# Rebalancing the expert-FFN hidden split, weight splits, row-loading order and setup work across the engines

A Trainium2 kernel in raw Bass, reviewed for correctness before it was run.

## The reference

~~~python
import numpy as np
import jax
import jax.numpy as jnp
def _softmax(x, axis=-1):
    return jax.nn.softmax(x, axis=axis)
def _gelu(x):
    return jax.nn.gelu(x, approximate=True)
def _silu(x):
    return jax.nn.silu(x)
def _sigmoid(x):
    return jax.nn.sigmoid(x)
def _layernorm(x, axis=-1, eps=1e-05):
    m = jnp.mean(x, axis=axis, keepdims=True)
    v = jnp.var(x, axis=axis, keepdims=True)
    return (x - m) / jnp.sqrt(v + eps)
def _scatter_add(tgt, idx, src, axis=0):
    return tgt.at[idx].add(src)
def _segment_sum(src, seg, n):
    return jax.ops.segment_sum(src, seg, n)
kernel_name = 'mk_adj_ffn_d1_adj_r2_63a4e3'
def setup_inputs(seed: int=0):
    np.random.seed(seed)
    _w = jnp.asarray
    def _rec_inputs():
        import jax
        import jax.numpy as jnp
        _gk = jax.random.key(seed)
        x = -0.000929 + 1 * jax.random.normal(jax.random.fold_in(_gk, 1), (16, 512, 256), jnp.float32)
        _w = (1.0 + jnp.arange(512, dtype=jnp.float32)) ** (-0.5)
        _w = _w / _w.mean()
        _pij = jnp.clip(0.0078125 * _w[:, None] * _w[None, :], 0.0, 1.0)
        _a = jax.random.uniform(jax.random.fold_in(_gk, 2), (512, 512)) < _pij
        adj = _a.astype(jnp.int32)
        return (x, adj)
    x, adj = _rec_inputs()
    def _L0_gnn_setup():
        import jax, jax.numpy as jnp
        import numpy as np
        B, K, DIN, DOUT = (32, 64, 256, 256)
        key = jax.random.key(seed)
        k1, k2, k3, k4 = jax.random.split(key, 4)
        x = jax.random.normal(k1, (B, K, DIN), dtype=jnp.float32)
        adj = jax.random.randint(k2, (K, K), 0, 2, dtype=jnp.int32)
        W = jax.random.normal(k3, (DOUT, 2 * DIN), dtype=jnp.float32) * 0.02
        b = jax.random.normal(k4, (DOUT,), dtype=jnp.float32) * 0.02
        return {'x': x, 'adj': adj, 'W': W, 'b': b}
    _L0_gnn_all = _L0_gnn_setup()
    _L0_gnn_in = {k: v for k, v in _L0_gnn_all.items() if k in ('W', 'b')}
    del _L0_gnn_all
    def _L0_ffn_setup():
        import jax, jax.numpy as jnp
        import numpy as np
        B, N, D, E = (8, 4096, 256, 8)
        H = 2 * D
        key = jax.random.key(seed)
        ks = jax.random.split(key, 7)
        s = 0.02
        return {'x': jax.random.normal(ks[0], (B, N, D), dtype=jnp.float32), 'W1': jax.random.normal(ks[1], (E, D, H), dtype=jnp.float32) * s, 'b1': jnp.zeros((E, H), dtype=jnp.float32), 'W2': jax.random.normal(ks[2], (E, H, D), dtype=jnp.float32) * s, 'b2': jnp.zeros((E, D), dtype=jnp.float32), 'Wg': jax.random.normal(ks[3], (D, E), dtype=jnp.float32) * s, 'bg': jnp.zeros((E,), dtype=jnp.float32)}
    _L0_ffn_all = _L0_ffn_setup()
    _L0_ffn_in = {k: v for k, v in _L0_ffn_all.items() if k in ('W1', 'b1', 'W2', 'b2', 'Wg', 'bg')}
    del _L0_ffn_all
    return {'x': x, 'adj': adj, 'L0_gnn_W': _L0_gnn_in['W'], 'L0_gnn_b': _L0_gnn_in['b'], 'L0_ffn_W1': _L0_ffn_in['W1'], 'L0_ffn_b1': _L0_ffn_in['b1'], 'L0_ffn_W2': _L0_ffn_in['W2'], 'L0_ffn_b2': _L0_ffn_in['b2'], 'L0_ffn_Wg': _L0_ffn_in['Wg'], 'L0_ffn_bg': _L0_ffn_in['bg']}
def reference(x, adj, L0_gnn_W, L0_gnn_b, L0_ffn_W1, L0_ffn_b1, L0_ffn_W2, L0_ffn_b2, L0_ffn_Wg, L0_ffn_bg):
    import jax
    import jax.numpy as jnp
    def _L0_gnn_ref(x, adj, W, b):
        import jax, jax.numpy as jnp
        import numpy as np
        B, K, DIN, DOUT = (32, 64, 256, 256)
        Din = x.shape[-1]
        Wi, Wj = (W[:, :Din], W[:, Din:])
        mi = jnp.einsum('bkd,od->bko', x, Wi)
        mj = jnp.einsum('bkd,od->bko', x, Wj)
        a = adj.astype(x.dtype)
        deg = a.sum(axis=1)
        out = deg[None, :, None] * (mi + b) + jnp.einsum('ij,bjo->bio', a, mj)
        return out
    def _L0_ffn_ref(x, W1, b1, W2, b2, Wg, bg):
        import jax, jax.numpy as jnp
        import numpy as np
        B, N, D, E = (8, 4096, 256, 8)
        H = 2 * D
        Bs, Ns, Ds = x.shape
        xf = x.reshape(Bs * Ns, Ds)
        logits = xf @ Wg + bg
        idx = jnp.argmax(logits, axis=-1)
        out = jnp.zeros_like(xf)
        num_experts = W1.shape[0]
        for e in range(num_experts):
            h = jax.nn.relu(xf @ W1[e] + b1[e])
            y = h @ W2[e] + b2[e]
            out = jnp.where((idx == e)[:, None], y, out)
        return out.reshape(Bs, Ns, Ds)
    x = x + _L0_gnn_ref(_layernorm(x, axis=-1), adj, L0_gnn_W, L0_gnn_b)
    x = x + _L0_ffn_ref(_layernorm(x, axis=-1), L0_ffn_W1, L0_ffn_b1, L0_ffn_W2, L0_ffn_b2, L0_ffn_Wg, L0_ffn_bg)
    return x
_drawn_inputs = setup_inputs
def setup_inputs(seed=0):
    import zlib
    import numpy as np
    out = dict(_drawn_inputs(seed))
    spreads = {'L0_ffn_b1': (0.0, 0.565), 'L0_ffn_b2': (0.0, 0.1), 'L0_ffn_bg': (0.0, 0.1)}
    factors = {}
    for name, (base, spread) in spreads.items():
        noise = np.random.default_rng([zlib.crc32(name.encode()), seed]).standard_normal(out[name].shape)
        drawn = base * np.exp(spread * noise) if base else spread * noise
        out[name] = jnp.asarray(drawn.astype(out[name].dtype))
    for name, factor in factors.items():
        out[name] = (out[name] * factor).astype(out[name].dtype)
    return out
~~~

## The kernel before

This version passed the check below.

Parts that the change does not touch are left out, as marked.

~~~python
from contextlib import ExitStack
import concourse.bass as bass
from concourse import mybir
F32 = mybir.dt.float32
F32R = mybir.dt.float32r
BF16 = mybir.dt.bfloat16
I32 = mybir.dt.int32
U32 = mybir.dt.uint32
ALU = mybir.AluOpType
ACT = mybir.ActivationFunctionType
AX_X = mybir.AxisListType.X
P = 128
EPS = 1e-5
PAD = 4
TILE = 256
RING = 8
QUARTERS = 4
NO_TOKEN = 1 << 20
EXACT = 4096.0
def moe_gnn_kernel(nc, x, adj, gnn_w, gnn_b, w1, b1, w2, b2, wg, bg, out):
    B, S, D = x.shape
    E, _, H = w1.shape
    T = B * S
    NT = S // P
    KD = D // P
    KH = H // P
    TH = TILE // P
    CAP = T + TILE
    ROW = D + PAD
    HALF = NT // 2
    W1N, W2N = KD * H, KH * D
    QN = (W1N + W2N) // QUARTERS
    assert S == 512 and KD == 2 and KH == 4 and NT == 4 and B % 2 == 0 and B >= 8
    rows = nc.dram_tensor("expert_rows", (E * CAP, ROW), F32, kind="Internal").ap()
    out_rows = out.rearrange("b s d -> (b s) d")
    with ExitStack() as ctx:
        def sb(name, shape, dt=F32):
            return ctx.enter_context(nc.sbuf_tensor(name, shape, dt))
        def ps(name, shape):
            return ctx.enter_context(nc.psum_tensor(name, shape, F32))
        def sem(name):
            return ctx.enter_context(nc.semaphore(name))
        agg_ps = [ps(f"agg_ps{d}", [P, 2, S]) for d in range(KD)]
        fin_ps = ps("fin_ps", [P, NT, D])
        tr_ps = ps("tr_ps", [P, S])
        misc_ps = ps("misc_ps", [P, S])
        h_ps = [agg_ps[0][:, 0, 0:TILE], agg_ps[0][:, 1, 0:TILE], agg_ps[1][:, 0, 0:TILE], agg_ps[1][:, 1, 0:TILE]]
        y_ps = [fin_ps[:, 0, :], fin_ps[:, 2, :]]
        th_ps, tl_ps = tr_ps, misc_ps
        logit_ps = misc_ps[:, 0:NT * E]
        rank_ps = misc_ps[:, 64:64 + NT * E]
        total_ps = misc_ps[:, 128:128 + E]
        adjt_ps = [fin_ps[:, 0:HALF, :].rearrange("p t d -> p (t d)"), fin_ps[:, HALF:, :].rearrange("p t d -> p (t d)"),
                   tr_ps[:], misc_ps[:]]
        gwt_ps = agg_ps[1][:].rearrange("p w (c d) -> p (w c) d", d=D)
        b1t_ps = agg_ps[0][:, 0, 0:E * KH]
        big_ps = agg_ps[0][0:1, 1, 0:1]
        ident = sb("ident", [P, P])
        ident_r = sb("ident_r", [P, P], F32R)
        ones_b = sb("ones_b", [P, P], BF16)
# ... lines 61 to 161 left out
        CONSTS = 9
        SMALL = 4
# ... lines 164 to 203 left out
        s_slot = sem("slot_steps")
        s_sc = [sem(f"rows_scattered{i}") for i in range(2)]
        s_total = sem("totals")
        s_table = sem("table_steps")
        TABLE = 6
        s_base = sem("tiles_before_steps")
        s_fill = sem("filling_stored")
        s_raw = [sem(f"expert_weights_loaded{i}") for i in range(2)]
        s_ewh, s_ewl = sem("expert_weights_high"), sem("expert_weights_low")
        s_rt = sem("row_tile_loaded")
        s_bn3, s_mv3, s_ve3 = sem("bn3"), sem("mean_var3"), sem("eps_and_minus_mean3")
        s_rs3, s_sh3 = sem("inverse_std3"), sem("shift3")
        s_zn, s_znh, s_znl = sem("zn_written"), sem("zn_high"), sem("zn_low")
        s_zt = sem("zn_transposed")
        s_zth, s_ztl = sem("zn_transposed_high"), sem("zn_transposed_low")
        s_h = sem("hidden_chunks")
        s_hr, s_hh = sem("relu_chunks"), sem("hidden_high")
        s_hl, s_hl3 = sem("hidden_low"), sem("hidden_low_of_the_last_chunk")
        s_free = sem("ring_tiles_read")
        s_tok = sem("tokens_copied")
        s_yp = sem("output_products")
        s_y = sem("y_written")
        s_out = sem("output_scattered")
        s_passed = sem("waits_passed")
        def hold(engine):
            engine.sem_inc(s_passed, 1)
        def flat(a):
            return a.rearrange("p t e -> p (t e)")
        def nth_of_parity(b, parity, amount):
            return (b - parity) * (amount // 2) + amount
        def first(s):
            return isinstance(s, int) and s == 0
        def reused(b):
            return not isinstance(b, int) or b >= 2
        def later(b):
            return not isinstance(b, int) or b >= 1
        def stages(step, engine):
            first, last = 5, B - 3
            for s in range(-1, first):
                step(s, s % 2, lambda off, s=s: 0 <= s + off < B)
            with engine.Fori(0, (last - first) // 2) as pair:
                for u in range(2):
                    step(2 * pair + (first + u), (first + u) % 2, lambda off: True)
# ... lines 247 to 250 left out
        def _(sp):
            sp.dma_start(xin[0][:], x[0].rearrange("(t p) d -> p t d", p=P)).then_inc(s_x[0], 16)
            for h in range(2):
                sp.dma_start(adj_i[:, h * HALF:(h + 1) * HALF, :],
                             adj[h * HALF * P:(h + 1) * HALF * P].rearrange("(t p) s -> p t s", p=P)).then_inc(s_adj[h], 16)
            sp.dma_start(gw_n[:], gnn_w.rearrange("(o p) n -> p o n", p=P)).then_inc(s_gw, 16)
            sp.dma_start(xin[1][:], x[1].rearrange("(t p) d -> p t d", p=P)).then_inc(s_x[1], 16)
# ... lines 258 to 261 left out
            def load_expert(e, i):
                sp.dma_start(stage[:, i, 0:W1N].rearrange("p (k n) -> p k n", k=KD),
                             w1[e].rearrange("(k p) n -> p k n", p=P)).then_inc(s_raw[i], 16)
                sp.dma_start(stage[:, i, W1N:].rearrange("p (k n) -> p k n", k=KH),
                             w2[e].rearrange("(k p) n -> p k n", p=P)).then_inc(s_raw[i], 16)
            sp.wait_ge(s_adjt, 1)
            sp.wait_ge(s_big, 2)
            sp.wait_ge(s_deg, 1)
            for i in range(2):
                load_expert(i, i)
            with sp.Fori(1, B // 2) as pair:
                for parity in range(2):
                    b = 2 * pair + parity
                    sp.wait_ge(s_xb, 2 * (b - 1))
                    hold(sp)
                    sp.wait_ge(s_xn, NT * (b - 1))
                    hold(sp)
                    sp.dma_start(xin[parity][:], x[b].rearrange("(t p) d -> p t d", p=P)).then_inc(s_x[parity], 16)
            def fill_behind(e):
                end = sp.value_load(table_i[0:1, 3, bass.ds(e, 1)], min_val=0, max_val=E * CAP - TILE)
                sp.dma_start(rows[bass.ds(end, TILE), :].rearrange("(t p) n -> p t n", p=P),
                             filling[:]).then_inc(s_fill, 16)
            sp.wait_ge(s_table, 2)
            sp.wait_ge(s_const, CONSTS)
            fill_behind(0)
            sp.wait_ge(s_table, TABLE)
            for i in range(2):
                sp.wait_ge(s_sc[i], 16 * NT * B // 2)
            def load_tile(g, row):
                sp.wait_ge(s_free, 2 * g + 2)
                hold(sp)
                sp.wait_ge(s_rt, 16 * (g + 1))
                hold(sp)
                sp.dma_start(rt[:, bass.ds(g % RING, 1), :, :].rearrange("p a t n -> p (a t) n"),
                             rows[bass.ds(row, TILE), :].rearrange("(t p) n -> p t n", p=P)).then_inc(s_rt, 16)
            sp.sem_inc(s_rt, 16)
            with sp.Fori(0, E // 2) as pair:
                for i in range(2):
                    e = 2 * pair + i
                    tiles = sp.value_load(table_i[0:1, 1, bass.ds(e, 1)], min_val=1, max_val=T // TILE)
                    base = sp.value_load(table_i[0:1, 2, bass.ds(e, 1)], min_val=0, max_val=T // TILE + E)
                    sp.wait_ge(s_fill, 16 * (e + 1))
                    hold(sp)
                    with sp.If(e < E - 1):
                        fill_behind((e + 1) % E)
                    with sp.Fori(0, tiles) as n:
                        g = base + n
                        load_tile(g, e * CAP + n * TILE)
                    with sp.If(e < E - 2):
                        sp.wait_ge(s_ewl, QUARTERS * (e + 1))
                        hold(sp)
                        load_expert((e + 2) % E, i)
            total = sp.value_load(table_i[0:1, 2, E - 1:E], min_val=0, max_val=T // TILE + E) + sp.value_load(
                table_i[0:1, 1, E - 1:E], min_val=1, max_val=T // TILE)
            for n in range(3):
                load_tile(total + n, 0)
            sp.wait_ge(s_rt, 16 * (total + 4))
            hold(sp)
            sp.wait_ge(s_out, 16 * TH * (total + 1))
            hold(sp)
        @block.tensor
        def _(pe):
            pe.wait_ge(s_ident, 1)
            for t in range(NT):
                pe.wait_ge(s_adjf[t // HALF], t % HALF + 1)
                for j in range(NT):
                    m = pe.transpose(adjt_ps[j][:, t * P:(t + 1) * P], adj_f[:, t, j * P:(j + 1) * P], ident[:])
            m.then_inc(s_adjt, 1)
            pe.wait_ge(s_gw, 16)
            for c in range(2 * KD):
                for o in range(KD):
                    m = pe.transpose(gwt_ps[:, c, o * P:(o + 1) * P], gw_n[:, o, c * P:(c + 1) * P], ident[:])
            m.then_inc(s_gwt, 1)
            pe.wait_ge(s_small, 16 * SMALL)
            pe.transpose(b1t_ps, b1_n[:], ident[0:E * KH, 0:E * KH]).then_inc(s_b1t, 1)
            pe.wait_ge(s_big, 3)
            pe.wait_ge(s_ones, 1)
# ... lines 339 to 380 left out
            def step(s, p, has):
# ... lines 382 to 408 left out
                for t in range(NT):
                    if has(-1):
# ... lines 411 to 415 left out
                        if t % HALF == 0 and later(b):
                            pe.wait_ge(s_x1, 2 * b - 1 + t // HALF)
                        weight_products(q, t)
                    if has(-2) and t < 2:
# ... lines 420 to 452 left out
            def ffn(g, i):
# ... lines 454 to 463 left out
                for c in range(KH):
                    if c < KH - 1:
                        pe.wait_ge(s_hl, (KH - 1) * g + c + 1)
                    else:
                        transpose_rows(g + 1)
# ... lines 469 to 477 left out
            with pe.Fori(0, E // 2) as pair:
                for i in range(2):
                    e = 2 * pair + i
                    tiles = pe.value_load(table_i[0:1, 1, bass.ds(e, 1)], min_val=1, max_val=T // TILE)
                    base = pe.value_load(table_i[0:1, 2, bass.ds(e, 1)], min_val=0, max_val=T // TILE + E)
                    pe.wait_ge(s_ewl, QUARTERS * (e + 1))
                    hold(pe)
                    with pe.Fori(0, tiles) as n:
                        ffn(base + n, i)
        @block.scalar
        def _(act):
# ... lines 489 to 493 left out
            for t in range(HALF):
                act.wait_ge(s_adj[0], 16)
                act.activation(adj_f[:, t, :], adj_i[:, t, :], ACT.Copy, accum_out=deg[:, t:t + 1]).then_inc(s_adjf[0], 1)
            def setup():
                for j in range(HALF):
                    act.wait_ge(s_adjt, 1)
                    act.activation(adj_h[:, j, :], adjt_ps[j], ACT.Copy).then_inc(s_adjh, 1)
                act.wait_ge(s_degf, NT)
                act.activation(deg_h[:], deg_f[:], ACT.Copy).then_inc(s_degh, 1)
                act.wait_ge(s_b1t, 1)
                act.activation(b1_t[:], b1t_ps, ACT.Copy).then_inc(s_b1, 1)
                act.wait_ge(s_gwt, 1)
                act.activation(gw_h[:], gwt_ps, ACT.Copy).then_inc(s_gwh, 1)
                act.wait_ge(s_ident, 1)
                act.activation(ident_r[:], ident[:], ACT.Copy).then_inc(s_ident_r, 1)
            def step(s, p, has):
                q = 1 - p
                if first(s):
                    setup()
                if has(1):
# ... lines 514 to 518 left out
                    for t in range(NT):
                        act.activation(xn[:, t, :], xin[q][:, t, :], ACT.Identity, scale=rs1[:, t:t + 1],
                                       bias=sh1[:, t:t + 1]).then_inc(s_xn, 1)
                    act.wait_ge(s_xn, NT * (b + 1))
                    if reused(b):
# ... lines 524 to 530 left out
                if has(-2):
                    b = s - 2
                    act.wait_ge(s_sh2, b + 1)
                    for h in range(2):
# ... lines 535 to 538 left out
                        for t in range(h * HALF, (h + 1) * HALF):
                            act.activation(xm[:, t, :], x1[p][:, t, 0:D], ACT.Identity, scale=rs2[:, t:t + 1],
                                           bias=sh2[:, t:t + 1]).then_inc(s_xm, 1)
                        act.wait_ge(s_xm, NT * b + HALF * (h + 1))
                        if later(b):
                            act.wait_ge(s_tr, 2 * b)
# ... lines 545 to 556 left out
            act.wait_ge(s_table, TABLE)
            def split_quarter(e, i, k, tiles_done):
                act.wait_ge(s_raw[i], nth_of_parity(e, i, 32))
                if tiles_done is None:
                    act.wait_ge(s_fin, NT * B)
                else:
                    act.wait_ge(s_y, TH * (tiles_done + 1))
                act.activation(ew_h[i][:, bass.ds(k % QUARTERS * QN, QN)], stage[:, i, bass.ds(k % QUARTERS * QN, QN)], ACT.Copy).then_inc(s_ewh, 1)
            def normalise(g):
                act.wait_ge(s_sh3, g + 1)
# ... lines 567 to 569 left out
                for t in range(TH):
                    act.activation(zn[:, t, :], rt[:, bass.ds(g % RING, 1), t, 0:D].rearrange("p a d -> p (a d)"), ACT.Identity, scale=rs3[:, t:t + 1],
                                   bias=sh3[:, t:t + 1]).then_inc(s_zn, 1)
            def high_rows(g):
                act.wait_ge(s_zn, TH * (g + 1))
# ... lines 575 to 577 left out
            def copy_transposed(g):
                act.wait_ge(s_zt, g + 1)
                act.activation(zt_h[:].rearrange("p k n -> p (k n)"), th_ps[:], ACT.Copy).then_inc(s_zth, 1)
            for k in range(QUARTERS):
                split_quarter(0, 0, k, None)
            normalise(0)
            high_rows(0)
            normalise(1)
            copy_transposed(0)
            high_rows(1)
            with act.Fori(0, E // 2) as pair:
                for i in range(2):
                    e = 2 * pair + i
                    tiles = act.value_load(table_i[0:1, 1, bass.ds(e, 1)], min_val=1, max_val=T // TILE)
                    base = act.value_load(table_i[0:1, 2, bass.ds(e, 1)], min_val=0, max_val=T // TILE + E)
                    with act.Fori(0, tiles) as n:
                        g = base + n
                        for c in range(KH):
                            act.wait_ge(s_h, KH * g + c + 1)
                            act.activation(hr[:, c, :], h_ps[c], ACT.Relu,
                                           bias=b1_t[:, bass.ds(e * KH + c, 1)]).then_inc(s_hr, 1)
                        normalise(g + 2)
                        with act.If(n + QUARTERS * (e // (E - 1)) < QUARTERS):
                            split_quarter(e + 1, 1 - i, n, base)
                        copy_transposed(g + 1)
                        high_rows(g + 2)
                    for k in range(1, QUARTERS):
                        with act.If(tiles + QUARTERS * (e // (E - 1)) <= k):
                            split_quarter(e + 1, 1 - i, k, base)
        @block.vector
        def _(dve):
            def low_adjacency():
                for j in range(NT):
                    dve.wait_ge(s_adjh, NT)
                    dve.tensor_tensor(adj_l[:, j, :], adjt_ps[j], adj_h[:, j, :].bitcast(F32), ALU.subtract).then_inc(s_adjl, 1)
                dve.wait_ge(s_degh, 1)
                dve.wait_ge(s_degf, NT)
                dve.tensor_tensor(deg_l[:], deg_f[:], deg_h[:].bitcast(F32), ALU.subtract).then_inc(s_degl, 1)
            def sum_of_sizes(h):
                dve.wait_ge(s_adj[h], 16)
                dve.tensor_reduce(big[:, h:h + 1], adj_i[:, h * HALF:(h + 1) * HALF, :].rearrange("p t s -> p (t s)").bitcast(U32),
                                  AX_X, ALU.add).then_inc(s_big, 1)
            def statistics1(b, p):
                dve.wait_ge(s_x[p], nth_of_parity(b, p, 16))
                if later(b):
# ... lines 623 to 631 left out
                if later(b):
                    dve.wait_ge(s_sh1, b)
                dve.tensor_scalar(ve1[:], mv1[:, :, 1], EPS, None, ALU.add).then_inc(s_ve1, 1)
                dve.tensor_scalar(nm1[:], mv1[:, :, 0], -1.0, None, ALU.mult).then_inc(s_ve1, 1)
            def low_aggregate(s, p, d):
                dve.wait_ge(s_agh, 2 * s + d + 1)
                dve.tensor_tensor(ag[p][1][:, d], agg_ps[d][:], ag[p][0][:, d].bitcast(F32),
                                  ALU.subtract).then_inc(s_agl, 1)
            def add_x1(b, q, h):
                ts = slice(h * HALF, (h + 1) * HALF)
                dve.wait_ge(s_fin, NT * b + HALF * (h + 1))
                dve.tensor_tensor(x1[q][:, ts, 0:D], fin_ps[:, ts, :], xb[q][:, ts, :], ALU.add).then_inc(s_x1, 1)
                dve.wait_ge(s_x1, 2 * b + h + 1)
            def choose(b, p):
# ... lines 646 to 656 left out
                dve.wait_ge(s_gate, g + 3)
                dve.tensor_tensor(score[:], score[:], order[:], ALU.mult).then_inc(s_gate, 1)
                dve.wait_ge(s_gate, g + 4)
                dve.tensor_reduce(best[:], score[:], AX_X, ALU.max).then_inc(s_gate, 1)
# ... lines 661 to 667 left out
            def step(s, p, has):
# ... lines 669 to 671 left out
                if has(-3):
# ... lines 673 to 677 left out
                    dve.wait_ge(s_slot, 4 * b + 1)
                    dve.tensor_tensor(place[:], place[:], chosen[q][:], ALU.mult).then_inc(s_slot, 1)
                    dve.wait_ge(s_slot, 4 * b + 2)
                    dve.tensor_reduce(slot[:], place[:], AX_X, ALU.add).then_inc(s_slot, 1)
                    dve.wait_ge(s_slot, 4 * b + 3)
                    if reused(b):
                        dve.wait_ge(s_sc[q], nth_of_parity(b - 2, q, 16 * NT))
                    dve.tensor_copy(slot_i[q][:], slot[:]).then_inc(s_slot, 1)
                if has(0):
                    if reused(s):
                        dve.wait_ge(s_fin, NT * (s - 1))
                    low_aggregate(s, p, 0)
                if has(-2):
                    b = s - 2
                    for h in range(2):
                        ts = slice(h * HALF, (h + 1) * HALF)
                        dve.wait_ge(s_xmh, 2 * b + h + 1)
                        if later(b):
                            dve.wait_ge(s_tr, 2 * b)
                        dve.tensor_tensor(xm_l[:, ts, :], xm[:, ts, :], xm_h[:, ts, :].bitcast(F32),
                                          ALU.subtract).then_inc(s_xml, 1)
                if has(2):
                    statistics1(s + 2, p)
                if has(0):
                    low_aggregate(s, p, 1)
                if has(-1):
                    b = s - 1
                    dve.wait_ge(s_xb, 2 * (b + 1))
                    if reused(b):
                        dve.wait_ge(s_sc[q], nth_of_parity(b - 2, q, 16 * NT))
                        dve.wait_ge(s_xm, NT * (b - 1))
                    add_x1(b, q, 0)
                    if later(b):
                        dve.wait_ge(s_mv2, NT * b)
                    for t in range(HALF):
                        dve.bn_stats(st2[:, t, :], x1[q][:, t, 0:D]).then_inc(s_bn2, 1)
                if has(-2):
# ... lines 715 to 724 left out
                if has(-1):
                    dve.bn_stats(st2[:, HALF, :], x1[q][:, HALF, 0:D]).then_inc(s_bn2, 1)
                if has(-2):
                    b = s - 2
# ... lines 729 to 732 left out
                if has(-1):
                    b = s - 1
                    for t in range(HALF + 1, NT):
                        dve.bn_stats(st2[:, t, :], x1[q][:, t, 0:D]).then_inc(s_bn2, 1)
                    dve.wait_ge(s_bn2, NT * (b + 1))
# ... lines 738 to 743 left out
                    if later(b):
                        dve.wait_ge(s_sh2, b)
                    dve.tensor_scalar(ve2[:], mv2[:, :, 1], EPS, None, ALU.add).then_inc(s_ve2, 1)
                    dve.tensor_scalar(nm2[:], mv2[:, :, 0], -1.0, None, ALU.mult).then_inc(s_ve2, 1)
                    dve.tensor_copy(x1[q][:, :, D:D + 1].bitcast(I32),
                                    token_no[:, bass.ds(b * NT, NT)].unsqueeze(2)).then_inc(s_no, 1)
            statistics1(0, 0)
            sum_of_sizes(0)
            dve.wait_ge(s_adj[1], 16)
            for t in range(HALF, NT):
                dve.tensor_copy(adj_f[:, t, :], adj_i[:, t, :]).then_inc(s_adjf[1], 1)
            dve.wait_ge(s_adjf[1], HALF)
            dve.tensor_reduce(deg[:, HALF:], adj_f[:, HALF:, :], AX_X, ALU.add).then_inc(s_deg, 1)
            sum_of_sizes(1)
            dve.wait_ge(s_big, 2)
            dve.tensor_scalar(big[:, 2:3], big[:, 0:1], big[:, 1:2], EXACT, ALU.add, ALU.is_gt).then_inc(s_big, 1)
            for j in range(HALF, NT):
                dve.wait_ge(s_adjt, 1)
                dve.tensor_copy(adj_h[:, j, :], adjt_ps[j]).then_inc(s_adjh, 1)
            dve.wait_ge(s_bigp, 1)
            dve.tensor_copy(big_i[:], big_ps).then_inc(s_bigi, 1)
            dve.wait_ge(s_gwh, 1)
            dve.tensor_tensor(gw_l[:], gwt_ps, gw_h[:].bitcast(F32), ALU.subtract).then_inc(s_gwl, 1)
            dve.wait_ge(s_small, 16 * SMALL)
            dve.wait_ge(s_adjf[0], HALF)
            dve.wait_ge(s_deg, 1)
            for t in range(NT):
                dve.tensor_scalar(deg_b[:, t, :], gb[:], deg[:, t:t + 1], None, ALU.mult).then_inc(s_degb, 1)
            dve.wait_ge(s_const, CONSTS)
            stages(step, dve)
            dve.wait_ge(s_total, 1)
            dve.tensor_copy(table_i[:, 0, :], total_ps).then_inc(s_table, 1)
            dve.tensor_tensor(table_i[:, 3, :], total_ps, region[:, 0, :], ALU.add).then_inc(s_table, 1)
            dve.wait_ge(s_table, 2)
            dve.tensor_scalar(table_i[:, 2, :], table_i[:, 0, :], 1.0, 0.0, ALU.subtract, ALU.max).then_inc(s_table, 1)
            dve.wait_ge(s_table, 3)
            shift = TILE.bit_length() - 1
            dve.tensor_scalar(table_i[:, 1, :], table_i[:, 2, :], shift, None, ALU.logical_shift_right).then_inc(s_table, 1)
            dve.wait_ge(s_table, 4)
            dve.tensor_scalar(table_i[:, 1, :], table_i[:, 1, :], 1.0, None, ALU.add).then_inc(s_table, 1)
            dve.wait_ge(s_table, 5)
            dve.tensor_copy(table_f[:, 0, :], table_i[:, 1, :]).then_inc(s_base, 1)
            dve.wait_ge(s_base, 1)
            dve.tensor_tensor(tiles_earlier[:], earlier[:], table_f[:, 0:1, :].to_broadcast([P, E, E]), ALU.mult).then_inc(s_base, 1)
            dve.wait_ge(s_base, 2)
            dve.tensor_reduce(table_f[:, 1, :], tiles_earlier[:], AX_X, ALU.add).then_inc(s_base, 1)
            dve.wait_ge(s_base, 3)
            dve.tensor_copy(table_i[:, 2, :], table_f[:, 1, :]).then_inc(s_table, 1)
            dve.wait_ge(s_table, TABLE)
            def split_quarter(e, i, k):
                dve.wait_ge(s_ewh, QUARTERS * e + k + 1)
                dve.tensor_tensor(ew_l[i][:, bass.ds(k % QUARTERS * QN, QN)], stage[:, i, bass.ds(k % QUARTERS * QN, QN)],
                                  ew_h[i][:, bass.ds(k % QUARTERS * QN, QN)].bitcast(F32), ALU.subtract).then_inc(s_ewl, 1)
            def statistics3(g):
                dve.wait_ge(s_rt, 16 * (g + 2))
                if later(g):
                    dve.wait_ge(s_mv3, TH * g)
                for t in range(TH):
                    dve.bn_stats(st3[:, t, :], rt[:, bass.ds(g % RING, 1), t, 0:D].rearrange("p a d -> p (a d)")).then_inc(s_bn3, 1)
                dve.wait_ge(s_bn3, TH * (g + 1))
                if later(g):
# ... lines 805 to 809 left out
                if later(g):
                    dve.wait_ge(s_sh3, g)
                dve.tensor_scalar(ve3[:], mv3[:, :, 1], EPS, None, ALU.add).then_inc(s_ve3, 1)
                dve.tensor_scalar(nm3[:], mv3[:, :, 0], -1.0, None, ALU.mult).then_inc(s_ve3, 1)
            def low_rows(g):
                dve.wait_ge(s_znh, g + 1)
# ... lines 816 to 821 left out
            dve.sem_inc(s_y, TH)
            for k in range(QUARTERS):
                split_quarter(0, 0, k)
            statistics3(0)
            statistics3(1)
            low_rows(0)
            statistics3(2)
            copy_transposed(0)
            low_rows(1)
            with dve.Fori(0, E // 2) as pair:
                for i in range(2):
                    e = 2 * pair + i
                    tiles = dve.value_load(table_i[0:1, 1, bass.ds(e, 1)], min_val=1, max_val=T // TILE)
                    base = dve.value_load(table_i[0:1, 2, bass.ds(e, 1)], min_val=0, max_val=T // TILE + E)
                    with dve.Fori(0, tiles) as n:
                        g = base + n
                        for c in range(KH):
                            dve.wait_ge(s_hr, KH * g + c + 1)
                            dve.tensor_copy(hh[:, c, :], hr[:, c, :]).then_inc(s_hh, 1)
                            if c < KH - 1:
                                dve.wait_ge(s_hh, KH * g + c + 1)
                                dve.tensor_tensor(hl_[:, c, :], hr[:, c, :], hh[:, c, :].bitcast(F32),
                                                  ALU.subtract).then_inc(s_hl, 1)
                        statistics3(g + 3)
                        with dve.If(n + QUARTERS * (e // (E - 1)) < QUARTERS):
                            split_quarter(e + 1, 1 - i, n)
                        copy_transposed(g + 1)
                        dve.wait_ge(s_out, 16 * TH * (g + 1))
                        dve.wait_ge(s_free, 2 * (g + 1 + RING))
                        dve.tensor_copy(tok[:], tok_early[:]).then_inc(s_tok, 1)
                        for t in range(TH):
                            dve.wait_ge(s_yp, TH * g + t + 1)
                            dve.tensor_tensor(y[:, t, :], y_ps[t], res[:, t, :], ALU.add).then_inc(s_y, 1)
                        low_rows(g + 2)
                    for k in range(1, QUARTERS):
                        with dve.If(tiles + QUARTERS * (e // (E - 1)) <= k):
                            split_quarter(e + 1, 1 - i, k)
        @block.gpsimd
        def _(pool):
            pool.memset(ident[:], 0.0).then_inc(s_zero, 1)
            pool.wait_ge(s_zero, 1)
            pool.affine_select(out=ident[:], in_=ident[:], compare_op=ALU.not_equal, fill=1.0, base=0,
                               pattern=[[-1, P]], channel_multiplier=1).then_inc(s_ident, 1)
            pool.memset(ones_f[:], 1.0).then_inc(s_ones, 1)
            pool.memset(minus_half[:], -0.5).then_inc(s_half, 1)
            def shift(ve, nm, rs, sh, s_rs, s_sh, b, n):
                pool.tensor_tensor(rs[:], ve[:], minus_half[:, 0:n], ALU.pow).then_inc(s_rs, 1)
                pool.wait_ge(s_rs, b + 1)
                pool.tensor_tensor(sh[:], nm[:], rs[:], ALU.mult).then_inc(s_sh, 1)
            def shift1(b):
                pool.wait_ge(s_ve1, 2 * (b + 1))
# ... lines 873 to 877 left out
            pool.memset(filling[:], 0.0).then_inc(s_zero, 1)
            pool.iota(region_i[:], [[0, NT], [CAP, E]], base=0, channel_multiplier=0).then_inc(s_zero, 1)
            pool.iota(order_i[:], [[0, NT], [-1, E]], base=E, channel_multiplier=0).then_inc(s_zero, 1)
            pool.memset(earlier[:], 1.0).then_inc(s_zero, 1)
            pool.wait_ge(s_zero, 7)
            pool.affine_select(out=earlier[:], in_=earlier[:], compare_op=ALU.is_gt, fill=0.0, base=0,
                               pattern=[[1, E], [-1, E]], channel_multiplier=0).then_inc(s_const, 1)
            pool.affine_select(out=before_b[:], in_=before_b[:], compare_op=ALU.is_gt, fill=0.0, base=0,
                               pattern=[[1, P]], channel_multiplier=-1).then_inc(s_const, 1)
            pool.memset(filling[:, :, D:D + 1].bitcast(I32), NO_TOKEN).then_inc(s_const, 1)
            pool.tensor_copy(region[:], region_i[:]).then_inc(s_const, 1)
            pool.tensor_copy(order[:], order_i[:]).then_inc(s_const, 1)
            pool.iota(token_no[:], [[P, T // P]], base=0, channel_multiplier=1).then_inc(s_const, 1)
            pool.memset(seen[0][:], 0.0).then_inc(s_const, 1)
            for i in range(2):
                pool.memset(x1[i][:, :, D:], 0.0).then_inc(s_const, 1)
            pool.wait_ge(s_half, 1)
            shift1(0)
            pool.wait_ge(s_ident, 1)
            pool.wait_ge(s_adjf[0], HALF)
            pool.wait_ge(s_deg, 1)
            for t in range(NT):
                pool.tensor_scalar(deg_f[:, t, :], ident[:], deg[:, t:t + 1], None, ALU.mult).then_inc(s_degf, 1)
            def step(s, p, has):
                q = 1 - p
                if first(s):
                    pool.wait_ge(s_degb, NT)
                if has(0):
                    pool.wait_ge(s_x[p], nth_of_parity(s, p, 16))
                    for h in range(2):
                        ts = slice(h * HALF, (h + 1) * HALF)
                        if reused(s):
                            pool.wait_ge(s_x1, 2 * (s - 2) + h + 1)
                        pool.tensor_tensor(xb[p][:, ts, :], xin[p][:, ts, :], deg_b[:, ts, :], ALU.add).then_inc(s_xb, 1)
                if has(-2):
# ... lines 913 to 917 left out
                if has(-3):
# ... lines 919 to 921 left out
                    for t in range(NT):
                        pool.indirect_dma_start(out=rows, out_offset=bass.IndirectOffsetOnAxis(ap=slot_i[q][:, t:t + 1].bitcast(U32), axis=0),
                                                in_=x1[q][:, t, :], in_offset=None, bounds_check=E * CAP - 1,
                                                oob_is_err=False).then_inc(s_sc[q], 16)
                if has(1):
                    b = s + 1
# ... lines 928 to 938 left out
            def scatter_out(values, tokens):
                pool.indirect_dma_start(out=out_rows, out_offset=bass.IndirectOffsetOnAxis(ap=tokens.bitcast(U32), axis=0),
                                        in_=values, in_offset=None, bounds_check=T - 1,
                                        oob_is_err=False).then_inc(s_out, 16)
            for t in range(TH):
                scatter_out(filling[:, t, 0:D], filling[:, t, D:D + 1])
            def shift3(g):
                pool.wait_ge(s_ve3, 2 * (g + 1))
                if later(g):
                    pool.wait_ge(s_zn, TH * g)
                shift(ve3, nm3, rs3, sh3, s_rs3, s_sh3, g, TH)
            shift3(0)
            shift3(1)
            shift3(2)
            with pool.Fori(0, E) as e:
                tiles = pool.value_load(table_i[0:1, 1, bass.ds(e, 1)], min_val=1, max_val=T // TILE)
                base = pool.value_load(table_i[0:1, 2, bass.ds(e, 1)], min_val=0, max_val=T // TILE + E)
                with pool.Fori(0, tiles) as n:
                    g = base + n
                    pool.wait_ge(s_hh, KH * (g + 1))
                    pool.tensor_tensor(hl_[:, KH - 1, :], hr[:, KH - 1, :], hh[:, KH - 1, :].bitcast(F32),
                                       ALU.subtract).then_inc(s_hl3, 1)
                    pool.wait_ge(s_rt, 16 * (g + 2))
                    pool.wait_ge(s_y, TH * (g + 1))
                    hold(pool)
                    pool.tensor_tensor(res[:], rt[:, bass.ds(g % RING, 1), :, 0:D].rearrange("p a t d -> p (a t) d"),
                                       b2_sb[:, bass.ds(e * D, D)].unsqueeze(1).to_broadcast([P, TH, D]),
                                       ALU.add).then_inc(s_free, 1)
                    pool.wait_ge(s_tok, g + 1)
                    hold(pool)
                    pool.tensor_copy(tok_early[:].unsqueeze(2), rt[:, bass.ds(g % RING, 1), :, D:D + 1].rearrange("p a t d -> p (a t) d").bitcast(I32)).then_inc(s_free, 1)
                    shift3(g + 3)
                    pool.wait_ge(s_tok, g + 2)
# ... lines 972 to 975 left out
def kernel(**inputs):
# ... lines 977 to 982 left out
    for name in names:
        a = np.ascontiguousarray(inputs[name])
        arrays[name] = a
        args.append(nc.dram_tensor(name, a.shape, mybir.dt.from_np(a.dtype), kind="ExternalInput").ap())
    args.append(nc.dram_tensor("out", arrays["x"].shape, F32, kind="ExternalOutput").ap())
# ... lines 988 to 990 left out
~~~

## The change

The change moves work off the busiest engine at each point. ScalarE produces the high part of the first two hidden chunks straight from PSUM with a second Relu, so VectorE rounds only the last two. VectorE takes the diagonal degree matrix from GpSimd, computes the second batch's statistics during setup, and splits the next expert's weights at the end of each tile instead of in the middle. The sync engine waits for the row scatters inside the expert loop and stores the next expert's filling after the current expert's tile loads, and the conditions for leftover weight quarters become cheaper.

~~~diff
--- before.py
+++ after.py
@@ -27,8 +27,9 @@
     TH = TILE // P
     CAP = T + TILE
     ROW = D + PAD
     HALF = NT // 2
+    HALF_H = KH // 2
     W1N, W2N = KD * H, KH * D
     QN = (W1N + W2N) // QUARTERS
     assert S == 512 and KD == 2 and KH == 4 and NT == 4 and B % 2 == 0 and B >= 8
     rows = nc.dram_tensor("expert_rows", (E * CAP, ROW), F32, kind="Internal").ap()
@@ -216,9 +217,9 @@
         s_zn, s_znh, s_znl = sem("zn_written"), sem("zn_high"), sem("zn_low")
         s_zt = sem("zn_transposed")
         s_zth, s_ztl = sem("zn_transposed_high"), sem("zn_transposed_low")
         s_h = sem("hidden_chunks")
-        s_hr, s_hh = sem("relu_chunks"), sem("hidden_high")
+        s_hr, s_hh, s_hh_act = sem("relu_chunks"), sem("hidden_high"), sem("hidden_high_by_scalar")
         s_hl, s_hl3 = sem("hidden_low"), sem("hidden_low_of_the_last_chunk")
         s_free = sem("ring_tiles_read")
         s_tok = sem("tokens_copied")
         s_yp = sem("output_products")
@@ -284,10 +285,8 @@
             sp.wait_ge(s_table, 2)
             sp.wait_ge(s_const, CONSTS)
             fill_behind(0)
             sp.wait_ge(s_table, TABLE)
-            for i in range(2):
-                sp.wait_ge(s_sc[i], 16 * NT * B // 2)
             def load_tile(g, row):
                 sp.wait_ge(s_free, 2 * g + 2)
                 hold(sp)
                 sp.wait_ge(s_rt, 16 * (g + 1))
@@ -301,13 +300,15 @@
                     tiles = sp.value_load(table_i[0:1, 1, bass.ds(e, 1)], min_val=1, max_val=T // TILE)
                     base = sp.value_load(table_i[0:1, 2, bass.ds(e, 1)], min_val=0, max_val=T // TILE + E)
                     sp.wait_ge(s_fill, 16 * (e + 1))
                     hold(sp)
-                    with sp.If(e < E - 1):
-                        fill_behind((e + 1) % E)
+                    for parity in range(2):
+                        sp.wait_ge(s_sc[parity], 16 * NT * B // 2)
                     with sp.Fori(0, tiles) as n:
                         g = base + n
                         load_tile(g, e * CAP + n * TILE)
+                    with sp.If(e < E - 1):
+                        fill_behind((e + 1) % E)
                     with sp.If(e < E - 2):
                         sp.wait_ge(s_ewl, QUARTERS * (e + 1))
                         hold(sp)
                         load_expert((e + 2) % E, i)
@@ -589,22 +590,27 @@
                 for i in range(2):
                     e = 2 * pair + i
                     tiles = act.value_load(table_i[0:1, 1, bass.ds(e, 1)], min_val=1, max_val=T // TILE)
                     base = act.value_load(table_i[0:1, 2, bass.ds(e, 1)], min_val=0, max_val=T // TILE + E)
+                    more = QUARTERS * ((e + 1) // E) if i else 0
                     with act.Fori(0, tiles) as n:
                         g = base + n
                         for c in range(KH):
                             act.wait_ge(s_h, KH * g + c + 1)
                             act.activation(hr[:, c, :], h_ps[c], ACT.Relu,
                                            bias=b1_t[:, bass.ds(e * KH + c, 1)]).then_inc(s_hr, 1)
+                            if c < HALF_H:
+                                act.activation(hh[:, c, :], h_ps[c], ACT.Relu,
+                                               bias=b1_t[:, bass.ds(e * KH + c, 1)]).then_inc(s_hh_act, 1)
                         normalise(g + 2)
-                        with act.If(n + QUARTERS * (e // (E - 1)) < QUARTERS):
+                        with act.If(n + more < QUARTERS):
                             split_quarter(e + 1, 1 - i, n, base)
                         copy_transposed(g + 1)
                         high_rows(g + 2)
-                    for k in range(1, QUARTERS):
-                        with act.If(tiles + QUARTERS * (e // (E - 1)) <= k):
-                            split_quarter(e + 1, 1 - i, k, base)
+                    with act.If(tiles + more < QUARTERS):
+                        for k in range(1, QUARTERS):
+                            with act.If(tiles <= k):
+                                split_quarter(e + 1, 1 - i, k, base)
         @block.vector
         def _(dve):
             def low_adjacency():
                 for j in range(NT):
@@ -695,9 +701,9 @@
                         if later(b):
                             dve.wait_ge(s_tr, 2 * b)
                         dve.tensor_tensor(xm_l[:, ts, :], xm[:, ts, :], xm_h[:, ts, :].bitcast(F32),
                                           ALU.subtract).then_inc(s_xml, 1)
-                if has(2):
+                if has(2) and has(0):
                     statistics1(s + 2, p)
                 if has(0):
                     low_aggregate(s, p, 1)
                 if has(-1):
@@ -753,21 +759,25 @@
             for t in range(HALF, NT):
                 dve.tensor_copy(adj_f[:, t, :], adj_i[:, t, :]).then_inc(s_adjf[1], 1)
             dve.wait_ge(s_adjf[1], HALF)
             dve.tensor_reduce(deg[:, HALF:], adj_f[:, HALF:, :], AX_X, ALU.add).then_inc(s_deg, 1)
+            dve.wait_ge(s_ident, 1)
+            dve.wait_ge(s_adjf[0], HALF)
+            dve.wait_ge(s_deg, 1)
+            for t in range(NT):
+                dve.tensor_scalar(deg_f[:, t, :], ident[:], deg[:, t:t + 1], None, ALU.mult).then_inc(s_degf, 1)
             sum_of_sizes(1)
             dve.wait_ge(s_big, 2)
             dve.tensor_scalar(big[:, 2:3], big[:, 0:1], big[:, 1:2], EXACT, ALU.add, ALU.is_gt).then_inc(s_big, 1)
             for j in range(HALF, NT):
                 dve.wait_ge(s_adjt, 1)
                 dve.tensor_copy(adj_h[:, j, :], adjt_ps[j]).then_inc(s_adjh, 1)
             dve.wait_ge(s_bigp, 1)
             dve.tensor_copy(big_i[:], big_ps).then_inc(s_bigi, 1)
+            statistics1(1, 1)
             dve.wait_ge(s_gwh, 1)
             dve.tensor_tensor(gw_l[:], gwt_ps, gw_h[:].bitcast(F32), ALU.subtract).then_inc(s_gwl, 1)
             dve.wait_ge(s_small, 16 * SMALL)
-            dve.wait_ge(s_adjf[0], HALF)
-            dve.wait_ge(s_deg, 1)
             for t in range(NT):
                 dve.tensor_scalar(deg_b[:, t, :], gb[:], deg[:, t:t + 1], None, ALU.mult).then_inc(s_degb, 1)
             dve.wait_ge(s_const, CONSTS)
             stages(step, dve)
@@ -832,31 +842,37 @@
                 for i in range(2):
                     e = 2 * pair + i
                     tiles = dve.value_load(table_i[0:1, 1, bass.ds(e, 1)], min_val=1, max_val=T // TILE)
                     base = dve.value_load(table_i[0:1, 2, bass.ds(e, 1)], min_val=0, max_val=T // TILE + E)
+                    more = QUARTERS * ((e + 1) // E) if i else 0
                     with dve.Fori(0, tiles) as n:
                         g = base + n
                         for c in range(KH):
                             dve.wait_ge(s_hr, KH * g + c + 1)
-                            dve.tensor_copy(hh[:, c, :], hr[:, c, :]).then_inc(s_hh, 1)
+                            if c < HALF_H:
+                                dve.wait_ge(s_hh_act, HALF_H * g + c + 1)
+                            else:
+                                dve.tensor_copy(hh[:, c, :], hr[:, c, :]).then_inc(s_hh, 1)
                             if c < KH - 1:
-                                dve.wait_ge(s_hh, KH * g + c + 1)
+                                if c >= HALF_H:
+                                    dve.wait_ge(s_hh, (KH - HALF_H) * g + c - HALF_H + 1)
                                 dve.tensor_tensor(hl_[:, c, :], hr[:, c, :], hh[:, c, :].bitcast(F32),
                                                   ALU.subtract).then_inc(s_hl, 1)
                         statistics3(g + 3)
-                        with dve.If(n + QUARTERS * (e // (E - 1)) < QUARTERS):
-                            split_quarter(e + 1, 1 - i, n)
                         copy_transposed(g + 1)
                         dve.wait_ge(s_out, 16 * TH * (g + 1))
                         dve.wait_ge(s_free, 2 * (g + 1 + RING))
                         dve.tensor_copy(tok[:], tok_early[:]).then_inc(s_tok, 1)
                         for t in range(TH):
                             dve.wait_ge(s_yp, TH * g + t + 1)
                             dve.tensor_tensor(y[:, t, :], y_ps[t], res[:, t, :], ALU.add).then_inc(s_y, 1)
                         low_rows(g + 2)
-                    for k in range(1, QUARTERS):
-                        with dve.If(tiles + QUARTERS * (e // (E - 1)) <= k):
-                            split_quarter(e + 1, 1 - i, k)
+                        with dve.If(n + more < QUARTERS):
+                            split_quarter(e + 1, 1 - i, n)
+                    with dve.If(tiles + more < QUARTERS):
+                        for k in range(1, QUARTERS):
+                            with dve.If(tiles <= k):
+                                split_quarter(e + 1, 1 - i, k)
         @block.gpsimd
         def _(pool):
             pool.memset(ident[:], 0.0).then_inc(s_zero, 1)
             pool.wait_ge(s_zero, 1)
@@ -892,13 +908,8 @@
             for i in range(2):
                 pool.memset(x1[i][:, :, D:], 0.0).then_inc(s_const, 1)
             pool.wait_ge(s_half, 1)
             shift1(0)
-            pool.wait_ge(s_ident, 1)
-            pool.wait_ge(s_adjf[0], HALF)
-            pool.wait_ge(s_deg, 1)
-            for t in range(NT):
-                pool.tensor_scalar(deg_f[:, t, :], ident[:], deg[:, t:t + 1], None, ALU.mult).then_inc(s_degf, 1)
             def step(s, p, has):
                 q = 1 - p
                 if first(s):
                     pool.wait_ge(s_degb, NT)
@@ -954,9 +965,9 @@
                 tiles = pool.value_load(table_i[0:1, 1, bass.ds(e, 1)], min_val=1, max_val=T // TILE)
                 base = pool.value_load(table_i[0:1, 2, bass.ds(e, 1)], min_val=0, max_val=T // TILE + E)
                 with pool.Fori(0, tiles) as n:
                     g = base + n
-                    pool.wait_ge(s_hh, KH * (g + 1))
+                    pool.wait_ge(s_hh, (KH - HALF_H) * (g + 1))
                     pool.tensor_tensor(hl_[:, KH - 1, :], hr[:, KH - 1, :], hh[:, KH - 1, :].bitcast(F32),
                                        ALU.subtract).then_inc(s_hl3, 1)
                     pool.wait_ge(s_rt, 16 * (g + 2))
                     pool.wait_ge(s_y, TH * (g + 1))
~~~

## The check

The check is the build for the chip, then a run in the instruction-level simulator with its race detector on. The run must end, and the outputs must be finite and agree with the reference within bounds. The ways it can end:

A. it passes
B. a data race: two accesses to the same memory (SBUF, PSUM or DRAM) that nothing orders, a PSUM bank conflict among them
C. a semaphore race: a wait that different increments can meet, or an increment or clear that is not ordered with a wait and can change what the wait sees
D. deadlock or hang: instructions wait on each other for ever, whether the build finds the cycle, the simulator stops, or the run times out
E. NaN or inf turns up in an output or on the way
F. wrong values: finite, but they differ from the reference by more than the check allows
G. a read of memory that was never written or still holds another tile's data, or an access out of bounds
H. the build refuses the kernel: no space, an operand or instruction that the hardware rules do not allow, or a check of the builder such as low-precision accumulation
I. the chip stops the program with an error

## The review, before the run

**`hh`, now written by two engines (highest risk).** ScalarE writes chunks 0 and 1; VectorE writes chunks 2 and 3.
- Read after write: VectorE waits `s_hh_act >= HALF_H * g + c + 1` before the subtract. That subtract raises `s_hl`, which PE awaits, so PE is ordered behind ScalarE through VectorE.
- Write after read: for tile g, ScalarE first waits `s_h >= KH * g + c + 1`. PE issues those products in `ffn(g)`, after the output products of tile g-1. The Trainium skill (TensorE: Matmul & The Clock Gate) says matmuls complete in program order. The kernel already relies on this when only the last transpose raises `s_adjt`.
- VectorE's own reads of `hh[:, 0:2]` in tile g-1 precede `s_hl`, then PE, then `s_h`.

**`h_ps`, read twice.** PE overwrites bank c only in tile g+1, after waiting on `s_hl` of tile g. For c < 2 that wait now includes `s_hh_act`, so the second read is covered. The four chunks lie in four separate banks, so reading c while PE writes c+1 does not collide.

**Counts.**
- `s_hh` now rises 2 per tile. VectorE's c = 2 waits for 2g+1, and GpSimd waits for `(KH - HALF_H) * (g + 1)` = 2g+2, which is the c = 3 copy.
- `s_hh_act` rises 2 per tile; at g = 0 the waits are 1 and 2.
- The PE lines left out could await `s_hh` at the old count, which would hang. The visible waits there use `s_hl`, and the separate `s_hl3` covers the last chunk.

**Weight quarters.** `more` is 4 only for i = 1, e = 7, and otherwise 0.
- Tiles = 1, 2, 3 give leftovers {1,2,3}, {2,3}, {3}; four or more give none. Expert 7 gives none.
- ScalarE and VectorE use the same conditions, so `s_ewh` and `s_ewl` still reach 4 per expert.
- VectorE's split now follows the `y` adds and `low_rows(g + 2)`. These need PE's tile g and ScalarE's `high_rows(g + 2)`, and neither waits for the next expert's `s_ewl`.
- `statistics3(g + 3)` preceded the split before as well, so sync's wait on `s_ewl` faces no new need for row tiles.

**Sync engine.**
- Expert e waits `s_fill >= 16 * (e + 1)`. Fills 0 to e have been issued by then, with one in flight at a time.
- Expert regions are `CAP = T + TILE` rows apart, so filling e+1 cannot touch tile loads of e.
- Both `s_sc` waits are constants at their final value, 16·4·8 = 512. They precede every load and can repeat harmlessly.
- They stand directly before a `Fori` without the `hold` used elsewhere. Inside the body, `load_tile` still waits and holds before its DMA.

**Setup.**
- `deg_f` on VectorE waits for `s_ident`, `s_adjf[0]` and `s_deg`, which covers both halves of `deg` and the same-engine read. `s_degf` still reaches 4.
- It comes before VectorE's wait on `s_gwh`, whose producer (ScalarE's `setup`) needs `s_degf`, so no cycle forms.
- `deg_b` dropped two waits that VectorE has already passed.
- `statistics1(1, 1)` needs `s_x[1] >= 16`, loaded before sync's first wait, and `s_sh1 >= 1` from `shift1(0)`. GpSimd reaches `shift1(0)` needing only `statistics1(0, 0)`.
- `has(2) and has(0)` removes exactly s = -1, so batch 1 is counted once and the order of batches is kept.

**Numerics and build.** Both Relus see the same PSUM and bias. `hr - hh` is still the rounding remainder, and ScalarE already writes high parts from PSUM for `adj_h`. The only new construct is an `If` inside an `If`.

**Least trusted:** `hh` rewritten by ScalarE with only the `s_h` chain behind it, then the unheld `s_sc` waits. The visible lines close the first, and the later hold in `load_tile` largely closes the second.

A 0.80, B 0.07, C 0.02, D 0.05, E 0.01, F 0.02, G 0.01, H 0.02, I 0.00
Forecast: A.

## The result

The version passed the check.

## Which parts matter

Each of these was run through the same check:

- the change without its part at lines 757 to 769 (from `sum_of_sizes(1)`) of the kernel before: deadlocked ("DeadlockException: Deadlock detected! / simulate(): machine quiescent with 10 timeline(s) still parked — deadlock: /   core 0 I-2867: parked on SemWait { wait: SyncWait { sync_type: semaphore, id: 119, ant_name: Some("degree_diagonals"), wait_mode: sem_ge_imm, wait_value: Some(4), wait_reg: None }, receive_overhead_ns: 8 }")
- the change without its part at lines 856 to 958 (from `for k in range(1, QUARTERS):`) of the kernel before: failed with a data race ("RaceCondition: Single-core race (core 0) / WRITE(deg_f) without proper synchronization with prior op WRITE(deg_f) which is DVE instruction #15, but this WRITE is only synchronized with DVE instructions through #14. / Prior Instruction I-3737 : DVE TensorScalarPtr wait:S[degrees]>=1 out=[dt.float32@deg_f_set:[[512, 128], [1, 128]]] in=[dt.float32@ident_set:[[128, 128], [1, 128]], dt.float32@deg_set:[[4, 128], [1, 1]]] op0=AluOpType.mult reverse0=False op1=AluOpType.bypass reverse1=False apply_transpose=False is_tensor_scalar_addr=False is_scalar_tensor_te")

## Why

Two runs with a part left out bear on the move of `deg_f`. The rest is read from the code.

**`deg_f` has one writer, placed early enough.** GpSimd's loop is gone. VectorE now writes `deg_f` after waiting for `s_ident`, `s_adjf[0]` and `s_deg`, so `s_degf` reaches 4.
- Without the VectorE part, which also holds `statistics1(1, 1)`, the run deadlocked. Of 10 parked timelines the message shows one, on "degree_diagonals" at 4, which fits `act.wait_ge(s_degf, NT)`; the semaphore's declaration is left out.
- In that run no visible instruction raises `s_degf`. ScalarE's `setup` waits on it before it reaches `gw_h`. VectorE's `dve.wait_ge(s_gwh, 1)` comes later and waits for ScalarE.
- That order also shows a slip: the `deg_f` loop placed after VectorE's wait on `s_gwh` would close the cycle (not run).
- Without the part holding the GpSimd removal, both engines wrote `deg_f`. The detector reported that one write was synchronised with VectorE only through #14, while the other write was #15. `s_deg >= 1` orders a reader behind the reduce, not behind the loop that now follows it.

**Batch 1 statistics happen once.** Step s = -1 used to call `statistics1(1, 1)`. `has(2) and has(0)` removes only that call, because for s >= 0 `has(2)` implies `has(0)`. On the lines shown, the new setup call needs `s_x[1] >= 16` and `s_sh1 >= 1`, and GpSimd's `shift1(0)` needs only the statistics of batch 0 and its own constants. Keeping both calls would put the counts of these statistics a batch ahead (not run).

**`hh` has two writers on separate chunks.** ScalarE writes chunks 0 and 1, and VectorE writes 2 and 3.
- Reads are ordered by `dve.wait_ge(s_hh_act, HALF_H * g + c + 1)`, then `s_hl`, which PE awaits.
- The rewrite in the next tile stands behind `s_h`, the same event that stood behind VectorE's old copy through `s_hr`.
- The `s_hh_act` wait also covers the second read of `h_ps[c]`. The `s_hr` of that chunk alone would not, since the first Relu raises it before the second has run (not run without it).

**Counts.** `s_hh` rises by 2 per tile. VectorE waits for 2g+1 at c = 2, and GpSimd for 2g+2. The old `KH * (g + 1)` would ask for 4 when tile 0 yields 2. The second part-removed run kept that old wait, but the race was reported first.

**Quarters.** `more` is 4 only for expert 7. For 1, 2, 3 or at least 4 tiles, both engines run leftovers {1,2,3}, {2,3}, {3} or none. `ew_h` is reused only behind `s_y >= TH * (base + 1)`, which the change leaves alone.

**Row loads.** Every load still follows both `s_sc` waits at 512 and `s_fill >= 16 * (e + 1)`. Filling e+1 lands in another region of `CAP` rows.

**Not settled.** No run isolates the `hh` split, the moved quarters or the sync reorder, and which listed line was parked as I-2867 is not stated.

Other routings are open too, in both versions. VectorE passes `statistics3(g + 3)` before the split of its tile. Sync waits for `s_ewl` of expert e before it loads the tiles of e+1. If expert e-1 has at most 4 tiles and expert e at most 2 (1 <= e < E - 2), these two could wait on each other. This is read from the code, not run.

## On a chip

The pass does not show that the rebalancing is faster on a chip, and no timing is shown. By the PSUM skill page, two engines on one bank and quadrant at once raise an error. The code keeps the four `h_ps` chunks in four banks, and PE's visible waits hold the first three until `s_hl`. The check's race detector reported no bank conflict; no chip run is shown.

## The review in hindsight

The forecast was right. Two steps stand out. One was tracing `s_hh_act` through VectorE's subtract to `s_hl` and PE, which covers both the new writer of `hh` and the second read of `h_ps`. The other was placing the new `deg_f` loop before VectorE's wait on `s_gwh`, "so no cycle forms".

The first part-removed run supports the second step in part, since it did not try another placement: with no producer of `deg_f` (and without `statistics1(1, 1)`, which is in the same part), the kernel deadlocked with a wait for 4 parked on "degree_diagonals". The count "`s_degf` still reaches 4" was therefore the right thing to check.

The review did not say that deleting GpSimd's loop was itself needed for ordering, and the second run shows that it was. It compared the need for row tiles only with the old version, which suffices for this check. It did not ask which tile counts make that need safe.

## What to carry to other kernels

When a buffer's producer moves to another engine, check both halves of the move: that the new engine raises the semaphore before anything it waits on depends on it, and that the old writer is gone. Here one half without the other gave a deadlock, and the reverse gave a race between two writers. A wait on an earlier instruction of an engine does not order work that is later inserted after that instruction.
